# A change to a kernel

A Trainium2 kernel in raw Bass. Each change is traced through the code before it is run; then its result is given, and at the end why.

## The inputs

The reference program's inputs, by name, type and shape:

~~~text
x: float32 [3125, 128]
src: int32 [103125]
dst: int32 [103125]
edge_attr_64: float32 [103125, 64]
L0_gnn_W1: float32 [128, 128]
L0_gnn_b1: float32 [128]
L0_gnn_W2: float32 [128, 128]
L0_gnn_b2: float32 [128]
L1_gnn_W: float32 [128, 128]
L1_gnn_att: float32 [4, 32]
L2_gnn_gamma: float32 [128]
L2_gnn_beta: float32 [128]
L2_gnn_Wl: float32 [128, 256]
L2_gnn_bl: float32 [256]
L2_gnn_Wr: float32 [128, 256]
L2_gnn_br: float32 [256]
L2_gnn_att: float32 [2, 128]
L2_gnn_res_W: float32 [128, 128]
L2_gnn_bias: float32 [128]
L3_gnn_k2f_W: float32 [64, 128]
L3_gnn_Wi: float32 [128, 128]
L3_gnn_bi: float32 [128]
L3_gnn_Wj: float32 [128, 128]
L3_gnn_bj: float32 [128]
L3_gnn_res_int_W1: float32 [3, 128, 128]
L3_gnn_res_int_b1: float32 [3, 128]
L3_gnn_res_int_W2: float32 [3, 128, 128]
L3_gnn_res_int_b2: float32 [3, 128]
L3_gnn_dense_W: float32 [128, 128]
L3_gnn_dense_b: float32 [128]
L3_gnn_u: float32 [128]
L3_gnn_res_at_W1: float32 [2, 128, 128]
L3_gnn_res_at_b1: float32 [2, 128]
L3_gnn_res_at_W2: float32 [2, 128, 128]
L3_gnn_res_at_b2: float32 [2, 128]
~~~

## The kernel

This version passes the check below. Parts that the changes do not touch are left out, as marked.

~~~python
from contextlib import ExitStack
import numpy as np
import concourse.bass as bass
from concourse import mybir
ALU = mybir.AluOpType
ACT = mybir.ActivationFunctionType
AX = mybir.AxisListType
F32 = mybir.dt.float32
I32 = mybir.dt.int32
BF16 = mybir.dt.bfloat16
FP16 = mybir.dt.float16
P = 128
F = 128
WIN = 20
PARTS = 3
WROWS = WIN * PARTS
HROWS = 64
# ... lines 18 to 23 stand in the diff
FAR = 2.0 ** 100
NEAR = 2.0 ** 97
CHUNK = 512
BANKS = 8
GROUP = 24
# ... lines 29 to 31 left out
HEADS2 = 2
STRIDE1 = WIN
STRIDE2 = 32
def ceil_div(a, b):
    return -(-a // b)
class Tile:
# ... lines 38 to 59 stand in the diff
class Kernel:
    def __init__(self, nc, ctx, ins, out):
        self.nc, self.ctx, self.ins, self.out = nc, ctx, ins, out
        self.n_nodes = ins["x"].shape[1] * P
        self.blocks = ins["x"].shape[1]
        self.tiles = ins["src_rows"].shape[0]
    def sb(self, name, shape, dt=F32):
        return self.ctx.enter_context(self.nc.sbuf_tensor(name, shape, dt))
class Heads:
    def __init__(self, k, layer, heads, stride, tiles):
        self.heads, self.stride, self.cells = heads, stride, heads * stride
        self.zs = 1 if layer == 1 else heads
        self.att = [k.sb(f"att_cells{layer}_{h}", [F, self.cells]) for h in range(self.zs)]
        self.far = k.sb(f"far{layer}", [HROWS, self.cells], BF16)
        self.place = k.sb(f"place{layer}", [self.cells, WIN])
        self.own = k.sb(f"own{layer}", [self.cells, F if layer == 1 else heads])
        self.partial = k.partial[:, 0:self.zs * tiles * WIN].rearrange("p (z t n) -> p z t n", z=self.zs, n=WIN)
class Stage:
# ... lines 78 to 80 left out
    def sem(self, name):
        s = self.ctx.enter_context(self.nc.semaphore(f"{self.name}_{name}"))
        self.sems.append(s)
        return s
    def pool_dma_sem(self, name):
        s = self.sem(name)
        self.pool_dma.append(s)
        return s
# ... lines 89 to 103 left out
def load_everything(k):
    nc, ins = k.nc, k.ins
    B, T, N = k.blocks, k.tiles, k.n_nodes
    k.bank = [k.ctx.enter_context(nc.psum_tensor(f"bank{i}", [P, CHUNK], F32)) for i in range(BANKS)]
# ... lines 108 to 110 left out
    k.fa, k.fb = k.fab[:, 0, :], k.fab[:, 1, :]
    k.acc = k.sb("acc", [P, 2, N])
    k.partial = k.sb("partial", [P, HEADS2 * T * WIN])
    k.inv_sqrt_deg = k.partial[:, 0:N]
    k.inv_sqrt_deg_nm = k.sb("inv_sqrt_deg_nm", [P, B])
    k.scores = k.partial[:, N:N + 4 * T * SUB]
    k.stat = k.sb("stat", [P, B])
    k.stat2 = k.sb("stat2", [P, B])
    k.wide = k.sb("wide", [P, 2, N])
    k.cells = B * WIN
# ... lines 121 to 134 left out
    k.spare = k.sb("spare", [P, 1])
# ... lines 136 to 140 left out
    k.rows = k.wide[:, :, :].rearrange("p a n -> p (a n)")[:, 0:T * WIN]
    k.best = k.sb("best", [1, 2 * HEADS1])
# ... lines 143 to 145 left out
    k.soft2 = Heads(k, 2, HEADS2, STRIDE2, T)
# ... lines 147 to 150 left out
    k.iota_i = k.wide[:, 0, 0:k.cells].bitcast(I32)
    k.iota_c = k.sb("iota_c", [P, k.cells], FP16)
    k.iota_d = k.sb("iota_d", [P, DIGIT], BF16)
    k.iota_pi = k.sb("iota_pi", [P, 1], I32)
    k.iota_p = k.sb("iota_p", [P, 1])
    k.iota_w = k.sb("iota_w", [P, 1])
    k.always = k.sb("always", [P, 1])
    k.ident = k.sb("ident", [P, P])
    k.ones = k.sb("ones", [P, P])
    k.lower = k.sb("lower", [P, P])
    k.eps = k.sb("eps", [P, 1])
# ... lines 162 to 173 stand in the diff
    k.top_cells = [k.sb(f"top_cells{i}", [k.soft2.cells, WIN]) for i in range(2)]
    k.counts = [a[:, :, :].rearrange("p a n -> p (a n)").bitcast(FP16)[:, 0:GROUP * k.cells].rearrange(
        "p (t c) -> p t c", c=k.cells) for a in (k.wide, k.fab)]
    k.cell_hot = [k.g[i][:, :, :].rearrange("p j f -> p (j f)").bitcast(FP16)[:, 0:SUB * k.cells].rearrange(
        "p (j c) -> p j c", c=k.cells) for i in range(RING)]
    k.low_hot = [k.zact[i % 2][:, i // 2, :].bitcast(FP16)[:, 0:TILE].rearrange("p (j n) -> p j n", n=P)
                 for i in range(RING)]
    k.src_row = [k.zact[i][:, 1, :].bitcast(I32) for i in range(2)]
    k.edge_rows = [k.sb(f"edge_rows{i}", [P, TILE]) for i in range(2)]
    k.attr = [rows[0:64, :] for rows in k.edge_rows]
    k.table1 = nc.dram_tensor("table1", [N, F], F32).ap()
    k.table2 = nc.dram_tensor("table2", [N, 2 * F], F32).ap()
    k.parts1 = nc.dram_tensor("parts1", [N, PARTS, F], BF16).ap()
    k.parts2 = nc.dram_tensor("parts2", [N, PARTS, 2 * F], BF16).ap()
    k.isd = nc.dram_tensor("isd", [N], F32).ap()
    k.local_rows = nc.dram_tensor("local_rows", [T, TILE], BF16).ap()
    k.sums = [[nc.dram_tensor(f"sums{i}_{j}", [N + P, F], F32).ap() for j in range(SUB)] for i in range(2)]
    k.all_counts = nc.dram_tensor("counts", [T, P, k.cells], FP16).ap()
    k.w = {}
    loads = []
    def weight(name, src, shape):
        k.w[name] = k.sb("w_" + name, shape)
        loads.append((k.w[name], src))
# ... lines 197 to 208 left out
    for name in ("L0_gnn_b2", "L2_gnn_bl", "L2_gnn_br", "L3_gnn_bj"):
        n = ins[name].shape[0]
        weight(name, ins[name].rearrange("(o f) -> o f", o=1).to_broadcast([P, n]), [P, n])
    k.att1 = k.sb("att1", [F, HEADS1])
# ... lines 213 to 219 stand in the diff
    loads.append((k.src_i, ins["src_edges"]))
    loads.append((k.first_i, ins["dst_first"].to_broadcast([P, T])))
    per_head = F // HEADS1
    with Stage(k, "setup") as st:
        loaded, made, done, flat = st.sem("loaded"), st.sem("made"), st.sem("done"), st.sem("flat")
        cast = st.sem("cast")
        with st.block() as block:
            @block.sync
            def _(sp):
                with nc.allow_non_contiguous_dma(reason="bias and attention columns, first destinations"):
                    for dst, src in loads:
                        full = dst[:, :, :] if len(dst.shape) == 3 else dst[:, :]
                        sp.dma_start(full, src).then_inc(loaded, 16)
                sp.wait_ge(loaded, 16 * len(loads))
            @block.gpsimd
            def _(pool):
# ... lines 236 to 253 left out
                pool.memset(k.best[:, :], 0.0).then_inc(flat, 1)
# ... lines 255 to 274 left out
                pool.affine_select(out=two.own[:, :], in_=two.own[:, :], compare_op=ALU.is_ge, fill=0.0,
                                   base=0, pattern=[[-STRIDE2, HEADS2]], channel_multiplier=1).then_inc(flat, 1)
# ... lines 277 to 300 left out
            def _(pe):
                pe.wait_ge(loaded, 16 * len(loads))
                pe.wait_ge(made, 3)
                pe.transpose(k.bank[1][:, 0:HEADS2], k.att2_rows[:, :],
                             k.ident[0:HEADS2, 0:HEADS2]).then_inc(done, 1)
            @block.vector
            def _(dve):
# ... lines 308 to 316 left out
                dve.tensor_scalar(k.iota_w[:, :], k.iota_w[:, :], ROUND, None, ALU.add).then_inc(cast, 1)
                dve.wait_ge(cast, 3)
                dve.tensor_scalar(k.iota_w[:, :], k.iota_w[:, :], -ROUND, None, ALU.add)
                dve.wait_ge(loaded, 16 * len(loads))
# ... lines 321 to 352 left out
def store_local_rows(k):
    nc, cols = k.nc, k.tiles * SUB
    blocks = ceil_div(cols, P)
    rows = k.wide[:, 0, :].bitcast(BF16)[:, 0:blocks * P]
    with Stage(k, "locals") as st:
        turned, copied, stored = st.sem("turned"), st.sem("copied"), st.sem("stored")
        with st.block() as block:
# ... lines 360 to 365 left out
            def _(act):
                for b in range(blocks):
                    n = min(P, cols - b * P)
                    act.wait_ge(turned, b + 1)
                    act.copy(rows[0:n, b * P:(b + 1) * P], k.bank[b][0:n, 0:P]).then_inc(copied, 1)
            @block.sync
            def _(sp):
                flat = k.local_rows.rearrange("t (j e) -> (t j) e", e=P)
                for b in range(blocks):
                    n = min(P, cols - b * P)
                    sp.wait_ge(copied, b + 1)
                    sp.dma_start(flat[b * P:b * P + n, :], rows[0:n, b * P:(b + 1) * P]).then_inc(stored, 16)
# ... lines 378 to 383 left out
        counted, summed, step = st.sem("counted"), st.sem("summed"), st.sem("step")
# ... lines 385 to 415 left out
def product_stage(k, name, count, product, engine, take):
    with Stage(k, name) as st:
        ready, taken = st.sem("product_ready"), st.sem("product_taken")
        with st.block() as block:
# ... lines 420 to 424 left out
            def taker(eng):
                for c in range(count):
                    eng.wait_ge(ready, c + 1)
                    take(eng, c, k.bank[c % BANKS]).then_inc(taken, 1)
# ... lines 429 to 465 left out
def table_rows(k, name, src, weight, bias, table):
    width = weight.shape[1]
    rows = k.wide[:, :, :].rearrange("p a n -> p (a n)")[:, 0:k.blocks * width]
# ... lines 469 to 478 left out
def store_table(k, name, rows, table):
    with Stage(k, name + "_store") as st:
        stored = st.sem("stored")
        with st.block() as block:
            @block.sync
            def _(sp):
                sp.dma_start(table.rearrange("(b p) f -> p b f", p=P), rows).then_inc(stored, 16)
                sp.wait_ge(stored, 16)
def store_parts(k, name, rows, rest, parts, table):
    width = rows.shape[1] // k.blocks
# ... lines 489 to 492 left out
    with Stage(k, name) as st:
        rounded, left, stored = ([st.sem(f"rounded{c}") for c in range(PARTS)],
                                 [st.sem(f"left{c}") for c in range(PARTS - 1)], st.sem("stored"))
        with st.block() as block:
            @block.scalar
            def _(act):
                for g in range(G):
                    act.copy(cut(parts[0], g), cut(rows, g)).then_inc(rounded[0], 1)
                for c in range(1, PARTS):
                    for g in range(G):
                        act.wait_ge(left[c - 1], g + 1)
                        act.copy(cut(parts[c], g), cut(rest, g)).then_inc(rounded[c], 1)
# ... lines 505 to 514 left out
            def _(sp):
# ... lines 516 to 518 left out
                for c in range(PARTS):
                    sp.wait_ge(rounded[c], G)
                    sp.dma_start(to[:, :, c, :], parts[c].rearrange("p (b f) -> p b f", f=width)).then_inc(stored, 16)
                sp.wait_ge(stored, 16 * PARTS)
def layer_norm(k, name, src, dst, relu):
    B = k.blocks
    sq = k.wide[:, 0, :].rearrange("p (b f) -> p b f", f=F)
    cen = k.wide[:, 1, :].rearrange("p (b f) -> p b f", f=F)
    def wide(stat):
        return stat[:, :].unsqueeze(2).to_broadcast([P, B, F])
    with Stage(k, name) as st:
        step, squared, rooted = st.sem("step"), st.sem("squared"), st.sem("rooted")
        with st.block() as block:
            @block.vector
            def _(dve):
# ... lines 534 to 537 left out
                dve.tensor_tensor(cen, src[:, :, :], wide(k.stat), ALU.subtract).then_inc(step, 1)
# ... lines 539 to 557 left out
        step = st.sem("step")
# ... lines 559 to 564 left out
def gathered(k, slot, width):
    return k.g[slot][:, :, :].rearrange("p j f -> p (j f)")[:, 0:SUB * width].rearrange(
        "p (j f) -> p j f", f=width)
def load_indices(k, sp, idx_loaded, rows_loaded, t):
    for j in range(SUB):
        wait_count(sp, rows_loaded[t.slot][j], t.rounds * 16)
    sp.dma_start(k.idx[t.slot][:, :],
                 k.ins["src_rows"][bass.ds(t.t, 1), :, :].rearrange("o p j -> (o p) j")).then_inc(
                     idx_loaded[t.slot], 16)
def gather(k, pool, table, width, idx_loaded, gathers_begun, rows_loaded, t):
    pool.wait_ge(idx_loaded[t.slot], (t.rounds + 1) * 16)
    pool.sem_inc(gathers_begun, 1)
    g = gathered(k, t.slot, width)
    for j in range(SUB):
# ... lines 579 to 587 stand in the diff
def repeated(k, one_pass, rows=False):
    reset_windows(k)
    with k.nc.Fori(0, k.passes):
        place_windows(k)
        if rows:
            store_local_rows(k)
        one_pass()
def count_degrees(k):
    nc, cols, highs = k.nc, k.tiles * SUB, k.n_nodes // DIGIT
    steps = cols // COUNT
    high_f, work = k.wide[:, 0, 0:cols], k.wide[:, 1, 0:cols]
    high, low = k.acc[:, 0, :].bitcast(BF16)[:, 0:cols], k.acc[:, 1, :].bitcast(BF16)[:, 0:cols]
    found = k.h[0:highs, 0, 0:DIGIT]
    def rows(t, n, offset):
        return k.g[t.slot][:, :, :].rearrange("p j f -> p (j f)").bitcast(BF16)[
            :, offset:offset + COUNT * n].rearrange("p (c n) -> p c n", n=n)
    def high_rows(t):
        return rows(t, highs, 0)
# ... lines 606 to 610 left out
    with Stage(k, "deg") as st:
        step, digits, high_ready, low_ready, counted = (st.sem("step"), st.sem("digits"), st.sem("high_ready"),
                                                        st.sem("low_ready"), st.sem("counted"))
        rooted, inverted, stored, spread = st.sem("rooted"), st.sem("inverted"), st.sem("stored"), st.sem("spread")
        with st.block() as block:
            @block.vector
            def _(dve):
# ... lines 618 to 628 left out
                def both(t):
                    wait_count(dve, counted, t.t + 1 - RING)
# ... lines 631 to 665 left out
def over_groups(eng, tiles, lags, body):
    full, rest = tiles // GROUP, tiles % GROUP
# ... lines 668 to 673 left out
    head = ceil_div(deepest + 2, 2)
# ... lines 675 to 683 left out
        step = st.sem("step")
# ... lines 685 to 695 left out
        step = st.sem("step")
# ... lines 697 to 721 left out
        mm = pe.matmul(bank[:, 0:k.cells], k.low_hot[slot][:, j, :], k.cell_hot[slot][:, j, :],
                       start=(j == 0), stop=(j == SUB - 1))
# ... lines 724 to 731 left out
        mm = pe.matmul(out, parts[c][:, b * P:(b + 1) * P],
                       k.counts[g.par][:, 0:g.size, b * WIN:(b + 1) * WIN],
                       start=(b == 0 and c == 0), stop=(b == k.blocks - 1 and c == PARTS - 1))
# ... lines 735 to 742 left out
def build_counts(k, parts):
    def one_pass():
        count_cells(k)
        with Stage(k, "build") as st:
# ... lines 747 to 749 left out
            with st.block() as block:
                @block.vector
                def _(dve):
                    def hots_and_adds(now, past):
                        if past is not None:
                            dve.wait_ge(summed, past.g + 1)
                        for i in range(GROUP):
                            if now is not None and i < now.size:
                                wait_count(dve, counted, now.t + i + 1 - RING)
                                cell_one_hots(k, dve, i % RING, now.t + i).then_inc(hot_ready, 1)
# ... lines 760 to 763 left out
                def _(pe):
                    def counts_and_sums(now, past):
                        if past is not None:
                            wait_count(pe, added, past.t - GROUP)
                        for i in range(GROUP):
                            if now is not None and i < now.size:
                                pe.wait_ge(hot_ready, now.t + i + 1)
                                wait_count(pe, evicted, now.t + i + 1 - RING)
                                cell_counts(k, pe, i % RING, k.bank[i % RING]).then_inc(counted, 1)
# ... lines 773 to 781 left out
                def _(act):
                    def evict(now):
# ... lines 784 to 787 left out
                        for i in range(now.size):
                            act.wait_ge(counted, now.t + i + 1)
                            act.copy(k.counts[now.par][:, i, :], k.bank[i % RING][:, 0:k.cells]).then_inc(evicted, 1)
# ... lines 791 to 804 left out
def rebuild_counts(k):
    with Stage(k, "rebuild") as st:
        hot_ready, counted, evicted, stored, free = (st.sem("hot_ready"), st.sem("counted"), st.sem("evicted"),
                                                     st.sem("stored"), st.sem("free"))
        with st.block() as block:
# ... lines 810 to 820 left out
            def _(act):
                with act.Fori(0, k.rebuild) as t:
                    act.wait_ge(counted, t + 1)
                    act.copy(k.counts[0][:, 0, :], k.bank[0][:, 0:k.cells]).then_inc(evicted, 1)
# ... lines 825 to 833 left out
def sum_counted(k, parts):
    def one_pass():
        count_cells(k)
        rebuild_counts(k)
        with Stage(k, "counted") as st:
            loaded = [st.sem(f"loaded{i}") for i in range(2)]
            summed, added = st.sem("summed"), st.sem("added")
            with st.block() as block:
# ... lines 842 to 852 left out
                def _(pe):
                    def sums(now):
# ... lines 855 to 861 left out
                    over_groups(pe, k.tiles, (0,), sums)
# ... lines 863 to 872 left out
def half_rounds(t):
    return t.rounds * 2 + (1 if t.slot >= 2 else 0)
def load_window(k, sp, table, at, dst_loaded, win_loaded, t):
    width = table.shape[2]
    sp.dma_start(k.dst_row[t.slot][:, :],
# ... lines 878 to 885 stand in the diff
    depth = attr.shape[1]
    def one_pass():
        with Stage(k, "filt") as st:
            loads_begun = st.sem("loads_begun")
            dst_loaded = [st.sem(f"dst_loaded{i}") for i in range(RING)]
            win_loaded = [st.sem(f"win_loaded{i}") for i in range(RING)]
            attr_loaded = [st.sem(f"attr_loaded{i}") for i in range(2)]
            src_loaded = [st.sem(f"src_loaded{i}") for i in range(2)]
            scattered = [[st.pool_dma_sem(f"scattered{i}_{j}") for j in range(SUB)] for i in range(2)]
            onehot_t_ready, filter_ready, rows_ready = (st.sem("onehot_t_ready"), st.sem("filter_ready"),
# ... lines 896 to 899 left out
            def same(t):
                return gathered(k, t.two, F)
            def out_rows(t):
                return k.g[t.slot][:, :, :].rearrange("p j f -> p (j f)")[:, SUB * F:].rearrange(
                    "p (j f) -> p j f", f=F)
            with st.block() as block:
                @block.sync
                def _(sp):
                    def loads(t):
                        at = window_base(k, sp, t)
                        wait_count(sp, rows_ready, t.t + 1 - RING)
# ... lines 911 to 913 left out
                        sp.dma_start(k.attr[t.two][:, :],
                                     attr[bass.ds(t.t, 1), :, :].rearrange("o c e -> (o c) e")).then_inc(
# ... lines 916 to 918 left out
                        sp.dma_start(k.src_row[t.two][:, :],
                                     k.ins["src_flat"][bass.ds(t.t, 1), :].to_broadcast([P, TILE])).then_inc(
# ... lines 921 to 923 left out
                def _(pe):
                    def filters(t):
# ... lines 926 to 932 left out
                        pe.wait_ge(onehot_t_ready, t.t + 1)
                        pe.wait_ge(win_loaded[t.slot], (t.rounds + 1) * 16)
# ... lines 935 to 948 left out
                    over_tiles(pe, k.tiles, [(2, join), (0, filters)])
                @block.scalar
                def _(act):
                    def copy_rows(t):
                        act.wait_ge(rows_ready, t.t + 1)
                        wait_count(act, msg_ready, t.t - 1)
                        act.copy(k.zact[t.two][:, 0, :], k.bank[2 + t.two][:, :]).then_inc(copied, 1)
                    def copy_out(t):
# ... lines 957 to 959 left out
                        act.copy(out_rows(t).rearrange("p j f -> p (j f)"),
                                 k.bank[4 + t.two][:, :]).then_inc(out_ready, 1)
                    over_tiles(act, k.tiles, [(2, copy_out), (0, copy_rows)])
                @block.vector
                def _(dve):
# ... lines 965 to 971 stand in the diff
                        wait_count(dve, joined, t.t - 1)
                        dve.wait_ge(src_loaded[t.two], (half_rounds(t) + 1) * 16)
                        dve.tensor_tensor(same(t), row, mine.unsqueeze(2).to_broadcast([P, SUB, P]),
                                          ALU.is_equal).then_inc(same_ready, 1)
# ... lines 976 to 981 left out
                        dve.tensor_tensor(k.msg[t.two][:, :, :],
                                          k.zact[t.two][:, 0, :].rearrange("p (j f) -> p j f", f=F),
# ... lines 984 to 1002 left out
                def _(pool):
                    def scatter(t):
# ... lines 1005 to 1009 left out
                        for j in range(SUB):
                            pool.indirect_dma_start(
                                out=k.sums[t.two][j], out_offset=bass.IndirectOffsetOnAxis(
                                    ap=k.idx[t.slot][:, j:j + 1], axis=0),
                                in_=out_rows(t)[:, j, :], in_offset=None,
                                compute_op=ALU.add).then_inc(scattered[t.two][j], 16)
                    over_tiles(pool, k.tiles, [(1, scatter)])
# ... lines 1017 to 1019 left out
    repeated(k, one_pass, rows=True)
def attend(k, name, a, table, table_dst):
    gat = a.zs > 1
    width = F * a.zs
    cells, heads, stride = a.cells, a.heads, a.stride
    def z_bank(t, h):
        return k.bank[h * 2 + t.two]
    def score_bank(t):
        return k.bank[4 if gat else 2 + t.two][0:cells, :]
    def weight_bank(t):
        return k.bank[5 if gat else 4 + t.two][:, 0:SUB * cells]
    def sum_bank(t):
        return k.bank[6][0:cells, 0:width] if gat else k.bank[6 + t.two][:, 0:WIN]
    def turned_bank(t):
        return k.bank[7][:, 0:heads * cells]
    def top_bank(t):
        return k.bank[7][0:heads, 256:256 + WIN]
    def weights(t):
        return k.edge_rows[t.two][:, 0:SUB * cells].rearrange("p (j c) -> p j c", c=cells)
# ... lines 1039 to 1048 stand in the diff
        raised_ready, turned, weight_ready = st.sem("raised_ready"), st.sem("turned"), st.sem("weight_ready")
        sums_ready, kept = st.sem("sums_ready"), st.sem("kept")
        copied, sums_turned = st.sem("copied"), st.sem("sums_turned")
        cells_ready, top_turned, top_kept, best = (st.sem("cells_ready"), st.sem("top_turned"),
                                                   st.sem("top_kept"), st.sem("best"))
        with st.block() as block:
            @block.sync
            def _(sp):
                def indices(t):
# ... lines 1058 to 1073 stand in the diff
                    pe.wait_ge(win_loaded[t.slot], (t.rounds + 1) * 16)
                    pe.wait_ge(onehot_t_ready, t.t + 1)
                    wait_count(pe, act_ready, t.t - 1)
                    g = gathered(k, t.slot, width)
                    for j in range(SUB):
                        pe.wait_ge(rows_loaded[t.slot][j], (t.rounds + 1) * 16)
                        for h in range(a.zs):
                            pe.matmul(z_bank(t, h)[:, j * P:(j + 1) * P], g[:, j, h * F:(h + 1) * F],
                                      k.ident[:, :], is_transpose=True, start=(j == 0), stop=False,
# ... lines 1083 to 1095 stand in the diff
                                       stop=(h == a.zs - 1))
                    mm.then_inc(score_ready, 1)
                def turn(t):
                    pe.wait_ge(raised_ready, t.t + 1)
                    wait_count(pe, weight_ready, t.t if gat else t.t - 1)
# ... lines 1101 to 1105 left out
                def turn_top(t):
                    pe.wait_ge(cells_ready, t.t + 1)
                    wait_count(pe, best, t.t)
                    wait_count(pe, top_kept, t.t)
                    wait_count(pe, kept, t.t - 1)
# ... lines 1111 to 1113 left out
                def sums(t):
                    pe.wait_ge(weight_ready, t.t + 1)
                    wait_count(pe, copied if gat else kept, t.t if gat else t.t - 1)
                    g = gathered(k, t.slot, width)
                    if gat:
                        for j in range(SUB):
                            mm = pe.matmul(sum_bank(t), weights(t)[:, j, :], g[:, j, :], start=(j == 0),
                                           stop=(j == SUB - 1))
                    else:
                        c = F // heads
                        for h in range(heads):
                            for j in range(SUB):
                                mm = pe.matmul(sum_bank(t)[h * c:(h + 1) * c, :], g[:, j, h * c:(h + 1) * c],
                                               weights(t)[:, j, h * stride:h * stride + WIN], start=(j == 0),
                                               stop=(j == SUB - 1))
                    mm.then_inc(sums_ready, 1)
# ... lines 1130 to 1146 stand in the diff
                    act.wait_ge(z_ready, t.t + 1)
# ... lines 1148 to 1155 stand in the diff
                    act.wait_ge(top_ready, t.t + 1)
                    wait_count(act, turned, t.t - 1)
                    act.activation(raised(t), score_bank(t), ACT.Exp, bias=k.neg_top[0:cells, bass.ds(t.t, 1)],
                                   accum_out=k.weight_sum[0:cells, bass.ds(t.t, 1)]).then_inc(raised_ready, 1)
                def copy_sums(t):
                    act.wait_ge(sums_ready, t.t + 1)
                    wait_count(act, sums_turned, t.t - 1)
                    act.copy(k.tile_rows[t.two][:, :], sum_bank(t)).then_inc(copied, 1)
                def keep_sums(t):
                    act.wait_ge(sums_ready, t.t + 1)
# ... lines 1166 to 1183 stand in the diff
                def tops(t):
                    dve.wait_ge(score_ready, t.t + 1)
                    raw = k.neg_raw[0:cells, t.two:t.two + 1]
                    dve.tensor_reduce(raw, score_bank(t), AX.X, ALU.max, negate=True).then_inc(top_found, 1)
                    dve.wait_ge(top_found, t.t + 1)
                    dve.tensor_scalar(k.neg_top[0:cells, bass.ds(t.t, 1)], raw, NEAR, None,
                                      ALU.min).then_inc(top_ready, 1)
                    if gat:
                        wait_count(dve, top_turned, t.t - 1)
                        dve.wait_ge(top_ready, t.t + 1)
                        dve.tensor_scalar(k.top_cells[t.two][:, :], a.place[:, :],
                                          k.neg_top[0:cells, bass.ds(t.t, 1)], -1.0, ALU.mult,
                                          ALU.mult).then_inc(cells_ready, 1)
                def edge_weights(t):
                    dve.wait_ge(turned, t.t + 1)
                    wait_count(dve, sums_ready, t.t - 1)
                    dve.tensor_copy(k.edge_rows[t.two][:, 0:SUB * cells], weight_bank(t)).then_inc(weight_ready, 1)
                def best_of_nodes(t):
                    at = window_base(k, dve, t)
                    dve.wait_ge(top_turned, t.t + 1)
                    wait_count(dve, sums_turned, t.t)
                    dve.tensor_copy(k.rows[0:heads, bass.ds(t.t * WIN, WIN)], top_bank(t)).then_inc(top_kept, 1)
                    wait_count(dve, best, t.t)
                    m = k.node_top[:, bass.ds(at, WIN)]
                    dve.tensor_tensor(m, m, top_bank(t), ALU.max).then_inc(best, 1)
                def keep_sums(t):
                    dve.wait_ge(sums_turned, t.t + 1)
                    dve.tensor_copy(a.partial[:, :, bass.ds(t.t, 1), :].rearrange("p z t n -> p z (t n)"),
# ... lines 1212 to 1221 stand in the diff
                             columns[0:a.cells, bass.ds(g.t, n)].unsqueeze(2).to_broadcast([a.cells, n, WIN]),
                             a.place[:, :].unsqueeze(1).to_broadcast([a.cells, n, WIN]), ALU.mult)
def tiles_of(flat, g):
    return flat[:, bass.ds(g.t * WIN, g.size * WIN)]
def add_rows(k, eng, added, total, rows, g):
    for lo in range(0, g.size, BATCH):
        n = min(BATCH, g.size - lo)
        for i, at in enumerate(window_bases(k, eng, g.t + lo, n)):
            wait_count(eng, added, g.t + lo + i)
            z = total[:, bass.ds(at, WIN)]
            eng.tensor_tensor(z, z, rows[:, (lo + i) * WIN:(lo + i + 1) * WIN], ALU.add).then_inc(added, 1)
def merge_additive(k):
    a, heads, cells = k.soft1, HEADS1, k.soft1.cells
    flat = k.partial[:, 0:k.tiles * WIN]
    with Stage(k, "addm") as st:
        step, turned, spread, raised = st.sem("step"), st.sem("turned"), st.sem("spread"), st.sem("raised")
        factors_ready, sums_ready, rows_ready = st.sem("factors_ready"), st.sem("sums_ready"), st.sem("rows_ready")
# ... lines 1239 to 1248 left out
        with st.block() as block:
            @block.vector
            def _(dve):
# ... lines 1252 to 1278 left out
                def spread_and_add(now, past):
                    if now is not None:
                        wait_count(dve, spread_ready, now.g - 1)
                        scale_columns(k, dve, a, factors(now), k.factor, now).then_inc(factors_ready, 1)
                        scale_columns(k, dve, a, row_sums(now), k.weight_sum, now).then_inc(sums_ready, 1)
# ... lines 1284 to 1298 left out
            def _(pe):
# ... lines 1300 to 1304 left out
                def spreads(now):
# ... lines 1306 to 1309 left out
                    pe.wait_ge(sums_ready, now.g + 1)
# ... lines 1311 to 1334 left out
            def _(pool):
                pool.wait_ge(rescaled, 1)
                def rows(now):
# ... lines 1338 to 1343 left out
def merge_gat(k):
    a, heads, cells = k.soft2, HEADS2, k.soft2.cells
    flat = k.rows[0:heads, :]
    half = GROUP // 2
    with Stage(k, "gatm") as st:
        lowered, raised, sums_ready = [st.sem(f"lowered{i}") for i in range(2)], st.sem("raised"), st.sem("sums_ready")
# ... lines 1350 to 1355 left out
        def lower(eng, g, lo, hi, sem):
# ... lines 1357 to 1364 left out
            else:
                eng.sem_inc(sem, 1)
        with st.block() as block:
            @block.vector
            def _(dve):
                def spread_and_add(now, past):
                    if now is not None:
                        lower(dve, now, 0, half, lowered[0])
                        wait_count(dve, spread_ready, now.g - 1)
                        scale_columns(k, dve, a, row_sums(now), k.weight_sum, now).then_inc(sums_ready, 1)
# ... lines 1375 to 1405 left out
            def _(pe):
                def spreads(now):
# ... lines 1408 to 1411 left out
                    pe.wait_ge(sums_ready, now.g + 1)
# ... lines 1413 to 1420 left out
            def _(pool):
                def rows(now, past):
# ... lines 1423 to 1429 left out
def divide_additive(k):
    B, heads, c = k.blocks, HEADS1, F // HEADS1
    cs = chunks(k.n_nodes)
    with Stage(k, "div1") as st:
        sums_turned, step, ready, taken = st.sem("sums_turned"), st.sem("step"), st.sem("ready"), st.sem("taken")
        with st.block() as block:
            @block.tensor
            def _(pe):
# ... lines 1438 to 1440 left out
                mm.then_inc(sums_turned, 1)
# ... lines 1442 to 1447 left out
            def _(dve):
                dve.wait_ge(sums_turned, 1)
# ... lines 1450 to 1465 left out
def divide_gat(k):
    B, heads = k.blocks, HEADS2
    cs = chunks(k.n_nodes)
    srcs = [k.acc[:, 0, :], k.acc[:, 1, :], k.fb]
    with Stage(k, "div2") as st:
        sums_turned, step, ready = st.sem("sums_turned"), st.sem("step"), st.sem("ready")
        taken, summed = st.sem("taken"), st.sem("summed")
        with st.block() as block:
            @block.tensor
            def _(pe):
# ... lines 1476 to 1478 left out
                mm.then_inc(sums_turned, 1)
# ... lines 1480 to 1487 left out
            def _(dve):
                inverse = k.inverse[:, 0:B * heads]
                dve.wait_ge(sums_turned, 1)
# ... lines 1491 to 1511 left out
def gcn_layer(k):
    nc, B, N = k.nc, k.blocks, k.n_nodes
# ... lines 1514 to 1529 left out
    rows = k.wide[:, 0, :].rearrange("p (b f) -> p b f", f=F)
# ... lines 1531 to 1541 left out
    def wide(stat):
        return stat[:, :].unsqueeze(2).to_broadcast([P, B, F])
    with Stage(k, "soft") as st:
        step, raised = st.sem("step"), st.sem("raised")
        with st.block() as block:
            @block.vector
            def _(dve):
                dve.tensor_reduce(k.stat[:, :], logits, AX.X, ALU.max).then_inc(step, 1)
                dve.wait_ge(step, 1)
                dve.tensor_tensor(logits, logits, wide(k.stat), ALU.subtract).then_inc(step, 1)
# ... lines 1552 to 1556 left out
                dve.tensor_tensor(logits, logits, wide(k.stat2), ALU.mult).then_inc(step, 1)
# ... lines 1558 to 1587 left out
    repeated(k, one_pass, rows=True)
    divide_additive(k)
def gat_layer(k):
# ... lines 1591 to 1599 left out
    wide = k.wide[:, :, :].rearrange("p a n -> p (a n)")
# ... lines 1601 to 1612 left out
    repeated(k, one_pass, rows=True)
# ... lines 1614 to 1684 left out
def collect_sums(k):
    tables = [table for two in k.sums for table in two]
    total = k.h
    with Stage(k, "coll") as st:
# ... lines 1689 to 1691 left out
        with st.block() as block:
# ... lines 1693 to 1699 left out
            def _(dve):
                for n in range(len(tables)):
                    dve.wait_ge(loaded[n % 3], 16 * (n // 3 + 1))
                    wait_count(dve, added, n)
                    buf = bufs[n % 3].rearrange("p (b f) -> p b f", f=F)
                    if n == 0:
                        dve.tensor_copy(total[:, :, :], buf).then_inc(added, 1)
                    else:
                        dve.tensor_tensor(total[:, :, :], total[:, :, :], buf, ALU.add).then_inc(added, 1)
# ... lines 1709 to 1745 left out
def store_nodes(k):
    n = k.out.shape[0]
    full = n // P
    with Stage(k, "out") as st:
        stored = st.sem("stored")
        with st.block() as block:
            @block.sync
            def _(sp):
                sp.dma_start(k.out[0:full * P, :].rearrange("(b p) f -> p b f", p=P),
                             k.x[:, 0:full, :]).then_inc(stored, 16)
                sp.dma_start(k.out[full * P:n, :], k.x[0:n - full * P, full, :]).then_inc(stored, 16)
# ... lines 1757 to 1776 left out
    blocks, tiles = ceil_div(n, P), ceil_div(n_edges, 2 * TILE) * 2
# ... lines 1778 to 1799 left out
~~~

## The check

Each version is built for the chip and then run in the instruction-level simulator with its race detector on. The run must end, and the outputs must be finite and agree with the reference within bounds. A version can fail by a data race, a semaphore race, a deadlock, NaN or inf, wrong values, a read of memory that it has not written, or a refusal by the build. The simulator fills memory that was never written with NaN and refuses most reads of bytes that still belong to an earlier tile.

## Change 1, to the kernel above

~~~diff
--- before.py
+++ after.py
@@ -18,6 +18,7 @@
 SUB = 4
 TILE = P * SUB
 RING = 4
+DEEP = 6
 DIGIT = 64
 COUNT = 2 * SUB
 ROUND = 1.5 * 2 ** 23
@@ -38,22 +39,22 @@
     def __init__(self, t, slot, rounds):
         self.t, self.slot, self.rounds = t, slot, rounds
         self.two = slot % 2
-def over_tiles(eng, tiles, stages, head=1):
-    full = tiles // RING
+def over_tiles(eng, tiles, stages, head=1, ring=RING):
+    full = tiles // ring
     def step(s_round, s_slot, static):
         for lag, stage in stages:
-            slot = (s_slot - lag) % RING
+            slot = (s_slot - lag) % ring
             rounds = s_round if s_slot >= lag else s_round - 1
-            t = rounds * RING + slot
+            t = rounds * ring + slot
             if not static or 0 <= t < tiles:
                 stage(Tile(t, slot, rounds))
-    for s in range(head * RING):
-        step(s // RING, s % RING, True)
+    for s in range(head * ring):
+        step(s // ring, s % ring, True)
     with eng.Fori(head, full) as i:
-        for s in range(RING):
+        for s in range(ring):
             step(i, s, False)
-    for s in range(full * RING, tiles + max(lag for lag, _ in stages)):
-        step(s // RING, s % RING, True)
+    for s in range(full * ring, tiles + max(lag for lag, _ in stages)):
+        step(s // ring, s % ring, True)
 def wait_count(eng, sem, count):
     if not isinstance(count, int) or count > 0:
         eng.wait_ge(sem, count)
@@ -162,12 +163,15 @@
     k.half = k.sb("half", [P, 1])
     k.head_row = k.sb("head_row", [HEADS2, HEADS2 * P])
     k.head_mask = k.sb("head_mask", [F, HEADS1])
-    k.idx = [k.sb(f"idx{i}", [P, SUB], I32) for i in range(RING)]
-    k.g = [k.sb(f"gathered{i}", [P, SUB, 2 * F]) for i in range(RING)]
+    k.idx = [k.sb(f"idx{i}", [P, SUB], I32) for i in range(DEEP)]
+    spare = k.wide[:, :, :].rearrange("p a n -> p (a n)")[:, 2 * N - (DEEP - RING) * SUB * 2 * F:]
+    k.g = [k.sb(f"gathered{i}", [P, SUB, 2 * F])[:, :, :] for i in range(RING)] + [
+        spare[:, i * SUB * 2 * F:(i + 1) * SUB * 2 * F].rearrange("p (j f) -> p j f", f=2 * F)
+        for i in range(DEEP - RING)]
     k.msg = [k.sb(f"msg{i}", [P, SUB, F]) for i in range(2)]
-    k.dst_row = [k.sb(f"dst_row{i}", [HROWS, TILE], BF16) for i in range(RING)]
-    k.onehot_t = [k.sb(f"onehot_t{i}", [HROWS, TILE], BF16) for i in range(2)]
-    k.window = [k.sb(f"window{i}", [WROWS, 2 * F], BF16) for i in range(RING)]
+    k.dst_row = [k.sb(f"dst_row{i}", [HROWS, TILE], BF16) for i in range(DEEP)]
+    k.onehot_t = [k.sb(f"onehot_t{i}", [HROWS, TILE], BF16) for i in range(DEEP // 2)]
+    k.window = [k.sb(f"window{i}", [WROWS, 2 * F], BF16) for i in range(DEEP)]
     k.zact = [k.sb(f"zact{i}", [P, 2, TILE]) for i in range(2)]
     k.raised = [k.msg[i][:, :, :].rearrange("p j f -> p (j f)") for i in range(2)]
     k.tile_rows = [k.sb(f"tile_rows{i}", [k.soft2.cells, HEADS2 * F]) for i in range(2)]
@@ -213,7 +217,7 @@
     one, two = k.soft1, k.soft2
     k.att1_col = k.sb("att1_col", [F, 1])
     loads.append((k.att1_col, ins["L1_gnn_att"].rearrange("h (c o) -> (h c) o", o=1)))
-    k.att2_rows = k.sb("att2_rows", [HEADS2, F])
+    k.att2_rows = k.fa[0:HEADS2, 0:F]
     loads.append((k.att2_rows, ins["L2_gnn_att"]))
     loads.append((k.x, ins["x"]))
     loads.append((k.dst_i, ins["dst_edges"]))
@@ -579,9 +583,9 @@
         pool.indirect_dma_start(out=g[:, j, :], out_offset=None, in_=table,
                                 in_offset=bass.IndirectOffsetOnAxis(ap=k.idx[t.slot][:, j:j + 1], axis=0)
                                 ).then_inc(rows_loaded[t.slot][j], 16)
-def gather_sems(st):
-    idx_loaded = [st.sem(f"idx_loaded{i}") for i in range(RING)]
-    rows_loaded = [[st.pool_dma_sem(f"rows_loaded{i}_{j}") for j in range(SUB)] for i in range(RING)]
+def gather_sems(st, ring=RING):
+    idx_loaded = [st.sem(f"idx_loaded{i}") for i in range(ring)]
+    rows_loaded = [[st.pool_dma_sem(f"rows_loaded{i}_{j}") for j in range(SUB)] for i in range(ring)]
     return idx_loaded, st.sem("gathers_begun"), rows_loaded
 def window_base(k, eng, t):
     return eng.value_load(k.base_i[0:1, bass.ds(t.t, 1)], min_val=0, max_val=k.n_nodes - WIN)
@@ -878,8 +882,8 @@
                  k.local_rows[bass.ds(t.t, 1), :].to_broadcast([HROWS, TILE])).then_inc(dst_loaded[t.slot], 16)
     sp.dma_start(k.window[t.slot][0:WROWS, 0:width],
                  table[bass.ds(at, WIN), :, :].rearrange("n c f -> (n c) f")).then_inc(win_loaded[t.slot], 16)
-def make_onehot_t(k, dve, t):
-    return dve.tensor_scalar(k.onehot_t[t.two][:, :], k.dst_row[t.slot][:, :], k.iota_w[0:HROWS, 0:1],
+def make_onehot_t(k, dve, t, buf):
+    return dve.tensor_scalar(k.onehot_t[buf][:, :], k.dst_row[t.slot][:, :], k.iota_w[0:HROWS, 0:1],
                              k.always[0:HROWS, 0:1], ALU.is_equal, ALU.max)
 def scatter_filtered(k, table):
     attr = k.ins["attr_rows"]
@@ -965,7 +969,7 @@
                     def onehots(t):
                         wait_count(dve, rows_ready, t.t - 1)
                         dve.wait_ge(dst_loaded[t.slot], (t.rounds + 1) * 16)
-                        make_onehot_t(k, dve, t).then_inc(onehot_t_ready, 1)
+                        make_onehot_t(k, dve, t, t.two).then_inc(onehot_t_ready, 1)
                     def messages(t):
                         mine = k.src_f[:, bass.ds(t.t * SUB, SUB)]
                         row = k.src_row[t.two][:, :].rearrange("p (j e) -> p j e", e=P)
@@ -1039,10 +1043,10 @@
     def raised(t):
         return k.raised[t.two][0:cells, :]
     with Stage(k, name) as st:
-        idx_loaded, gathers_begun, rows_loaded = gather_sems(st)
+        idx_loaded, gathers_begun, rows_loaded = gather_sems(st, DEEP)
         loads_begun, scores_begun, turns_begun = st.sem("loads_begun"), st.sem("scores_begun"), st.sem("turns_begun")
-        dst_loaded = [st.sem(f"dst_loaded{i}") for i in range(RING)]
-        win_loaded = [st.sem(f"win_loaded{i}") for i in range(RING)]
+        dst_loaded = [st.sem(f"dst_loaded{i}") for i in range(DEEP)]
+        win_loaded = [st.sem(f"win_loaded{i}") for i in range(DEEP)]
         onehot_t_ready, z_ready, slope_ready, act_ready = (st.sem("onehot_t_ready"), st.sem("z_ready"),
                                                            st.sem("slope_ready"), st.sem("act_ready"))
         score_ready, top_found, top_ready = st.sem("score_ready"), st.sem("top_found"), st.sem("top_ready")
@@ -1058,16 +1062,16 @@
                     load_indices(k, sp, idx_loaded, rows_loaded, t)
                 def loads(t):
                     at = window_base(k, sp, t)
-                    wait_count(sp, z_ready, t.t + 1 - RING)
+                    wait_count(sp, z_ready, t.t + 1 - DEEP)
                     sp.sem_inc(loads_begun, 1)
                     load_window(k, sp, table_dst, at, dst_loaded, win_loaded, t)
-                over_tiles(sp, k.tiles, [(0, indices), (0, loads)], head=2)
+                over_tiles(sp, k.tiles, [(0, indices), (0, loads)], head=2, ring=DEEP)
             @block.gpsimd
             def _(pool):
                 def rows(t):
-                    wait_count(pool, sums_ready, t.t + 1 - RING)
+                    wait_count(pool, sums_ready, t.t + 1 - DEEP)
                     gather(k, pool, table, width, idx_loaded, gathers_begun, rows_loaded, t)
-                over_tiles(pool, k.tiles, [(0, rows)], head=2)
+                over_tiles(pool, k.tiles, [(0, rows)], head=2, ring=DEEP)
             @block.tensor
             def _(pe):
                 def features(t):
@@ -1083,13 +1087,13 @@
                                       skip_group_check=True)
                     for h in range(a.zs):
                         mm = pe.matmul(z_bank(t, h)[:, :], k.window[t.slot][0:WROWS, h * F:(h + 1) * F],
-                                       k.onehot_t[t.two][0:WROWS, :], start=False, stop=True,
+                                       k.onehot_t[t.slot % 3][0:WROWS, :], start=False, stop=True,
                                        skip_group_check=True)
                     mm.then_inc(z_ready, 1)
                 def scores(t):
                     wait_count(pe, raised_ready, t.t if gat else t.t - 1)
                     pe.sem_inc(scores_begun, 1)
-                    pe.matmul(score_bank(t), a.far[:, :], k.onehot_t[t.two][:, :], start=True, stop=False)
+                    pe.matmul(score_bank(t), a.far[:, :], k.onehot_t[t.slot % 3][:, :], start=True, stop=False)
                     pe.wait_ge(act_ready, t.t + 1)
                     for h in range(a.zs):
                         mm = pe.matmul(score_bank(t), a.att[h][:, :], k.zact[t.two][:, h, :], start=False,
@@ -1130,17 +1134,18 @@
                 def turn_sums(t):
                     pe.wait_ge(copied, t.t + 1)
                     wait_count(pe, kept, t.t)
-                    pe.wait_ge(best, t.t + 1)
+                    pe.wait_ge(best, min(t.t + 2, k.tiles) if isinstance(t.t, int) else t.t + 2)
                     pe.sem_inc(turns_begun, 1)
                     for h in range(heads):
                         mm = pe.transpose(turned_bank(t)[:, h * cells:(h + 1) * cells],
                                           k.tile_rows[t.two][:, h * F:(h + 1) * F], k.ident[0:cells, 0:cells])
                     mm.then_inc(sums_turned, 1)
                 if gat:
-                    over_tiles(pe, k.tiles, [(3, turn_top), (4, turn_sums), (3, sums), (2, turn), (1, scores),
-                                             (0, features)], head=2)
+                    over_tiles(pe, k.tiles, [(3, scores), (5, turn_sums), (1, features), (4, sums), (3, turn),
+                                             (3, turn_top)], head=2, ring=DEEP)
                 else:
-                    over_tiles(pe, k.tiles, [(3, sums), (2, turn), (1, scores), (0, features)], head=2)
+                    over_tiles(pe, k.tiles, [(2, scores), (1, features), (3, turn), (4, sums)], head=2,
+                               ring=DEEP)
             @block.scalar
             def _(act):
                 def activate(t):
@@ -1148,8 +1153,7 @@
                     wait_count(act, score_ready, t.t - 1)
                     if gat:
                         for h in range(a.zs):
-                            m = act.mul(k.zact[t.two][:, h, :], z_bank(t, h)[:, :], 0.2)
-                        m.then_inc(slope_ready, 1)
+                            act.mul(k.zact[t.two][:, h, :], z_bank(t, h)[:, :], 0.2).then_inc(slope_ready, 1)
                     else:
                         act.activation(k.zact[t.two][:, 0, :], z_bank(t, 0)[:, :], ACT.Tanh).then_inc(act_ready, 1)
                 def raise_scores(t):
@@ -1166,18 +1170,18 @@
                     act.copy(a.partial[:, 0, bass.ds(t.t, 1), :].rearrange("p t n -> p (t n)"),
                              sum_bank(t)).then_inc(kept, 1)
                 if gat:
-                    over_tiles(act, k.tiles, [(3, copy_sums), (1, raise_scores), (0, activate)], head=2)
+                    over_tiles(act, k.tiles, [(3, raise_scores), (1, activate), (4, copy_sums)], head=2, ring=DEEP)
                 else:
-                    over_tiles(act, k.tiles, [(3, keep_sums), (1, raise_scores), (0, activate)], head=2)
+                    over_tiles(act, k.tiles, [(2, raise_scores), (1, activate), (4, keep_sums)], head=2, ring=DEEP)
             @block.vector
             def _(dve):
                 def onehots(t):
-                    wait_count(dve, score_ready, t.t - 1)
+                    wait_count(dve, score_ready, t.t + 1 - DEEP // 2)
                     dve.wait_ge(dst_loaded[t.slot], (t.rounds + 1) * 16)
-                    make_onehot_t(k, dve, t).then_inc(onehot_t_ready, 1)
+                    make_onehot_t(k, dve, t, t.slot % 3).then_inc(onehot_t_ready, 1)
                 def leaky(t):
-                    dve.wait_ge(slope_ready, t.t + 1)
                     for h in range(a.zs):
+                        dve.wait_ge(slope_ready, t.t * a.zs + h + 1)
                         za = k.zact[t.two][:, h, :]
                         m = dve.tensor_tensor(za, za, z_bank(t, h)[:, :], ALU.max)
                     m.then_inc(act_ready, 1)
@@ -1212,10 +1216,10 @@
                                     k.bank[7][:, 0:heads * (cells + stride)].rearrange(
                                         "p (z c) -> p z c", z=heads)[:, :, 0:WIN]).then_inc(kept, 1)
                 if gat:
-                    over_tiles(dve, k.tiles, [(4, keep_sums), (3, best_of_nodes), (2, edge_weights), (1, tops),
-                                              (0, onehots), (0, leaky)], head=2)
+                    over_tiles(dve, k.tiles, [(3, tops), (5, keep_sums), (0, onehots), (1, leaky),
+                                              (3, edge_weights), (3, best_of_nodes)], head=2, ring=DEEP)
                 else:
-                    over_tiles(dve, k.tiles, [(2, edge_weights), (1, tops), (0, onehots)], head=2)
+                    over_tiles(dve, k.tiles, [(0, onehots), (2, tops), (3, edge_weights)], head=2, ring=DEEP)
 def scale_columns(k, dve, a, out, columns, g):
     n = g.size
     return dve.tensor_tensor(out[0:a.cells, 0:n * WIN].rearrange("p (t n) -> p t n", n=WIN),
~~~

### Trace

1. The hunks, in diff order.
- `DEEP = 6` is new. `over_tiles` gains `ring`, default `RING`.
- `k.idx`, `k.dst_row` and `k.window` grow to six. `k.g` becomes four tensors plus two views on the end of `k.wide`. `k.onehot_t` becomes three.
- `k.att2_rows` moves to `k.fa[0:HEADS2, 0:F]`.
- `gather_sems` takes `ring`. `make_onehot_t` takes `buf`, and the filter stage passes `t.two`.
- `attend`: six-deep semaphores; `loads` and `rows` wait on `1 - DEEP`; the one-hot is indexed by `t.slot % 3`.
- `turn_sums` waits on `best` at `t.t + 2`, capped by `k.tiles`. New lags and orders on PE, ScalarE and VectorE. `slope_ready` now rises once per head. `onehots` waits on `t.t + 1 - DEEP // 2`.

2. `over_tiles` with `ring=6, head=2`. Static steps are s = 0..11, then `Fori(2, full)`, then the tail. At s = 13 in the loop (i = 2, s_slot = 1) with lag 3: slot = (1-3) % 6 = 4, rounds = 1, t = 10. That equals 13 - 3. Lag 5 at s = 12: slot 1, rounds 1, t = 7. The tail runs from `full * 6` to `tiles + max lag`. The arithmetic is sound for all lags up to 5. `t.two` is slot % 2, which equals t % 2 because 6 is even, and slot % 3 equals t % 3.

3. Ring reuse. `rows(6)` waits for `sums_ready >= 1`, so sums(0) has read g[0]. `loads(6)` waits for `z_ready >= 1`. features(0) has then read window[0], and it waited on `onehot_t_ready`, so dst_row[0] has been read too. `load_indices` for tile 6 waits on `rows_loaded[0][j] >= 16`, so the gather has consumed idx[0]. These close.

4. One-hot ring of three. onehots(3) waits for `score_ready >= 1`, so scores(0), the last reader of onehot_t[0], is done. features(0) sits before it on PE through `act_ready`. In the GAT order onehots(s) on VectorE needs scores(s-3), the first stage of PE step s. That scores needs `act_ready` of tile s-3, from leaky at VectorE step s-2. No cycle there.

5. Additive layer, PE `[(2, scores), (1, features), (3, turn), (4, sums)]`. At s = 7: scores(5) waits `raised_ready >= 4`, met by ScalarE step 5 (raise(3)). features(6) waits `act_ready >= 5`, activate(4) at ScalarE step 5. turn(4) needs raise(4) at step 6. sums(3) needs edge_weights(3) at VectorE step 6, and `kept >= 2`, keep_sums(1) at step 5. On ScalarE, activate(6) waits `score_ready >= 5`, scores(4). On VectorE, tops(5) needs scores(5), and edge_weights(4) needs turn(4) and sums(2). Nothing points backward, so this layer progresses. Banks alternate by parity, and each rewriter waits for the reader two tiles before.

6. Per-head `slope_ready`. Tile t head h waits for `2t + h + 1`. ScalarE raises it in order h = 0, 1, one per multiply: for t = 1 the waits are 3 and 4. Each counts only its own multiply and earlier ones. leaky(t) head 0 reads bank 0 or 1 and head 1 bank 2 or 3, while ScalarE may still read the other head's bank; those differ. Closed.

7. GAT, bank 7. `turned_bank` takes columns 0..127 and `top_bank` columns 256..275 of bank 7, both starting in partition 0's quadrant. The Trainium skill's PSUM page says a PE write beside a VectorE read in the same bank and quadrant is a collision whatever the columns. So turn_sums must not overlap best_of_nodes. PE at step s issues turn_sums(s-5) before turn_top(s-3), and turn_top(s-4) was issued one step earlier, so its reader best_of_nodes(s-4) must be either finished before turn_sums(s-5) or held until after it. The new `pe.wait_ge(best, ... t.t + 2)` asks for the first: with t = s-5 it demands best_of_nodes(t+1). Is the reverse direction consistent?

8. The reverse direction is in printed lines that no hunk touches. best_of_nodes(t) does `dve.wait_ge(top_turned, t.t + 1)`, then `wait_count(dve, sums_turned, t.t)`, and only at the end `.then_inc(best, 1)`. `sums_turned` rises once per turn_sums through `mm.then_inc(sums_turned, 1)`.

First tiles by hand:
- best_of_nodes(0): `sums_turned` count 0, so no wait; `best` becomes 1.
- turn_sums(0), PE step 5: needs `copied >= 1`, `kept` 0 (no wait), and `best >= min(2, k.tiles)`. With more than one tile that is 2.
- best_of_nodes(1), VectorE step 4: waits `sums_turned >= 1`, which only turn_sums(0) can give.
- turn_sums(0) waits for `best >= 2`, which only best_of_nodes(1) can give.

9. Does anything else raise either semaphore? Printed increments: `best` only in the `m` update of best_of_nodes, `sums_turned` only in turn_sums. The `k.rows` copy raises `top_kept`. Lines 1101-1105 and 1111-1113 are left out, but they belong to turn and turn_top, with no visible reason to touch these counts. In the old form turn_sums(0) needed `best >= 1`, met by best_of_nodes(0), so the pair was consistent. Now VectorE stops at step 4 in best_of_nodes(1), and PE at step 5 in turn_sums(0). This holds on every schedule, at the second tile.

10. Remaining places. The spare gather slots are the last 2048 fp32 columns of `wide`; `k.rows` uses the first `T * WIN`. Whether they overlap depends on T and N. `k.att2_rows` in `fa` is written by its load and read by PE after `loaded`; other setup users of `fab` are left out. SBUF growth is about 4.1 KB per partition (two idx, two dst_row, one onehot_t, two window) less 512 B; the total cannot be formed. Semaphores in the stage come to roughly 65, below the 256 on the core, of which some are reserved.

11. Weighing. The additive layer runs through on the printed waits. The GAT stage holds a certain cycle between turn_sums(0) and best_of_nodes(1). A possible overlap in `wide` is only conditional and would not remove the cycle. The forecast is a deadlock in the GAT attend stage.

Verdict before the run: it deadlocks (chance of passing: 4 in 100).

### Result

The version deadlocked.

~~~text
DeadlockException: Deadlock detected!
simulate(): machine quiescent with 6 timeline(s) still parked — deadlock:
  Core 0: PE waits for DVE, DVE waits for PE.
  The program has branches, so an instruction said to be still to come may never run.
  Core 0: PE is stuck at I-18899 (EventSemaphore, just before kernel.py:1140): gat_best (Sem237) is 1 and must be >= 2. DVE I-20210 (TensorTensor, kernel.py:1212) adds 1 on each pass of its loop, and DVE is stuck in that loop at I-20241; 21 more instructions would add to it.
  Core 0: DVE is stuck at I-20241 (TensorCopy, kernel.py:1209): gat_sums_turned (Sem241) is 0 and must be >= 1. PE I-18901 (Matmult, kernel.py:1140) would add 1, but comes 2 instructions after I-18899, where PE is stuck; 21 more instructions would add to it.
  Core 0: SP is stuck at I-18097 (EventSemaphore, just before kernel.py:881): gat_z_ready (Sem253) is 4 and must be >= 5. PE I-18803 (Matmult, kernel.py:1089) adds 1 on each pass of its loop, and PE is stuck in that loop at I-18899; 21 more instructions would add to it.
  Core 0: PL is stuck at I-18540 (EventSemaphore, just before kernel.py:583): gat_sums_ready (Sem244) is 1 and must be >= 2. PE I-18878 (Matmult, kernel.py:1124) adds 1 on each pass of its loop, and PE is stuck in that loop at I-18899; 21 more instructions would add to it.
  Core 0: ACT is stuck at I-19902 (EventSemaphore, just before kernel.py:1162): gat_top_ready (Sem248) is 2 and must be >= 3. DVE I-20187 (TensorScalarPtr, kernel.py:1193) adds 1 on each pass of its loop, and DVE is stuck in that loop at I-20241; 21 more instructions would add to it.
~~~

## Trying a fix

Step 8 of the trace found it: `gat_best` stands at 1 of 2 in `turn_sums(0)`, `gat_sums_turned` at 0 of 1 in `best_of_nodes(1)`. The new `t.t + 2` puts the reader first, so the reader's opposite wait must drop to the turn before its `turn_top`: `t.t - 1`.

~~~diff
--- before.py
+++ after.py
@@ -1206,5 +1206,5 @@
                     at = window_base(k, dve, t)
                     dve.wait_ge(top_turned, t.t + 1)
-                    wait_count(dve, sums_turned, t.t)
+                    wait_count(dve, sums_turned, t.t - 1)
                     dve.tensor_copy(k.rows[0:heads, bass.ds(t.t * WIN, WIN)], top_bank(t)).then_inc(top_kept, 1)
                     wait_count(dve, best, t.t)
~~~

`best_of_nodes(t)` now needs only `turn_sums(t-2)`, which PE issues before `turn_top(t)`. `turn_sums(t-1)` waits for `best` at `t + 1`, so bank 7 still has one user at a time, and the cap covers the last tile. `keep_sums(t-2)` precedes the reader on VectorE. Walking a steady step shows no other cycle. The remaining risk is what the deadlock hid: later GAT stages and the spare gather slots beside `k.rows` in `wide`. It seems modest. Chance of passing: 85 in 100.

The patched version passed the check.

The run confirms the one-line patch under the race detector; it was not run on a chip. It cures the cycle, gives up no overlap or hunk, and keeps the raised `best` wait. The relaxed wait adds no order: `top_turned` at `t.t + 1` already implies turn_sums(t-2), issued earlier on PE. The spare gather slots beside `k.rows` met no fault here, but no run tested them alone. The printed lines show no second place to mend.

## Why change 1 failed

The rule comes from the code and the message: two engines may not each wait for an increment that stands behind the other's wait.

In the kernel before the change, `best` at `t.t + 1` needed only best_of_nodes(t), and `sums_turned` at `t.t` put the next read of bank 7 after turn_sums(t).

A chip would hang too; the Trainium skill's page on debugging hangs lists an unsatisfiable set of semaphore waits as a cause (not run).

The trace in hindsight. Step 8 decided it, and steps 7 and 9 hold with it. Recounted: GAT step 5 stops PE before features(4), which fits `gat_z_ready` at 4, and tops(0) and tops(1) fit `gat_top_ready` at 2. Step 9 rested partly on left-out lines for turn and turn_top; the message settles it, because the two engines stand at exactly these two waits, with the counts at 1 and 0. Step 10 left open whether the spare gather slots in `wide` meet `k.rows`. The patched version has the same layout and passed, so the check met no fault there.

To carry over. When a wait on another engine's count is raised, write out the increment that it now needs and check that no wait in front of that increment needs, directly or through another engine, an instruction now held back.
